# A change to a kernel

A Trainium2 kernel in raw Bass. Each change is traced through the code before it is run; then its result is given, and at the end why.

## The inputs

From the reference program:

~~~python
kernel_name = 'mk_seq_preln_d1_jaxref_r4_24ad5a'
_drawn_inputs = setup_inputs
def setup_inputs(seed: int=0):
    np.random.seed(seed)
    _w = jnp.asarray
    def _L0_attn_setup():
        import jax, jax.numpy as jnp
        import numpy as np
        import math
        DIM = 256
        NUM_HEADS = 16
        HEAD_DIM = DIM // NUM_HEADS
        MAX_BIAS = 8.0
        SCALE = HEAD_DIM ** (-0.5)
        def _alibi_slopes(n):
            def pow2(n):
                start = 2.0 ** (-2.0 ** (-(math.log2(n) - 3)))
                return [start * start ** i for i in range(n)]
            if math.log2(n).is_integer():
                return pow2(n)
            c = 2 ** math.floor(math.log2(n))
            return pow2(c) + _alibi_slopes(2 * c)[0::2][:n - c]
        def _rotate_half(t):
            t1, t2 = jnp.split(t, 2, axis=-1)
            return jnp.concatenate([-t2, t1], axis=-1)
        key = jax.random.key(seed)
        k1, k2, k3, k4 = jax.random.split(key, 4)
        B, N, C = (2, 512, DIM)
        x = jax.random.normal(k1, (B, N, C), dtype=jnp.float32)
        qkv_w = jax.random.normal(k2, (3 * C, C), dtype=jnp.float32) * C ** (-0.5)
        proj_w = jax.random.normal(k3, (C, C), dtype=jnp.float32) * C ** (-0.5)
        proj_b = jax.random.normal(k4, (C,), dtype=jnp.float32) * 0.01
        slopes = jnp.asarray(np.array(_alibi_slopes(NUM_HEADS), dtype=np.float32))
        return {'x': x, 'qkv_w': qkv_w, 'proj_w': proj_w, 'proj_b': proj_b, 'slopes': slopes}
    _L0_attn_in = _L0_attn_setup()
    def _L0_ffn_setup():
        import jax, jax.numpy as jnp
        import numpy as np
        key = jax.random.key(seed)
        k1, k2, k3, k4, k5 = jax.random.split(key, 5)
        d_in, d_out, r = (256, 256, 32)
        x = jax.random.normal(k1, (8, 2048, d_in), dtype=jnp.float32)
        W = jax.random.normal(k2, (d_out, d_in), dtype=jnp.float32) * (1.0 / np.sqrt(d_in))
        b = jax.random.normal(k3, (d_out,), dtype=jnp.float32) * 0.01
        V_r = jax.random.normal(k4, (d_in, r), dtype=jnp.float32) * (1.0 / np.sqrt(d_in))
        C = jax.random.normal(k5, (d_out, r), dtype=jnp.float32) * (1.0 / np.sqrt(r))
        return {'x': x, 'W': W, 'b': b, 'V_r': V_r, 'C': C}
    _L0_ffn_in = _L0_ffn_setup()
    _d = {'L0_attn_x': _L0_attn_in['x'], 'L0_attn_qkv_w': _L0_attn_in['qkv_w'], 'L0_attn_proj_w': _L0_attn_in['proj_w'], 'L0_attn_proj_b': _L0_attn_in['proj_b'], 'L0_attn_slopes': _L0_attn_in['slopes'], 'L0_ffn_W': _L0_ffn_in['W'], 'L0_ffn_b': _L0_ffn_in['b'], 'L0_ffn_V_r': _L0_ffn_in['V_r'], 'L0_ffn_C': _L0_ffn_in['C']}
    _x0 = _d['L0_attn_x']
    _d['L0_attn_x'] = jax.random.normal(jax.random.fold_in(jax.random.key(seed), 1), (32, 512, 256), dtype=_x0.dtype)
    del _x0
    return _d
def setup_inputs(seed=0):
    import zlib
    import numpy as np
    out = dict(_drawn_inputs(seed))
    spreads = {}
    factors = {'L0_attn_proj_b': 6.307, 'L0_ffn_b': 8.0}
    for name, (base, spread) in spreads.items():
        noise = np.random.default_rng([zlib.crc32(name.encode()), seed]).standard_normal(out[name].shape)
        drawn = base * np.exp(spread * noise) if base else spread * noise
        out[name] = jnp.asarray(drawn.astype(out[name].dtype))
    for name, factor in factors.items():
        out[name] = (out[name] * factor).astype(out[name].dtype)
    return out
~~~

## The kernel

This version passes the check below. Parts that the changes do not touch are left out, as marked.

~~~python
from contextlib import ExitStack
import numpy as np
import concourse.bass as bass
from concourse import mybir
F32 = mybir.dt.float32
F32R = mybir.dt.float32r
ALU = mybir.AluOpType
ACT = mybir.ActivationFunctionType
P = 128
NB, N, C = 32, 512, 256
H, D = 16, 16
T = N // P
KC = C // P
HG = 4
G = H // HG
NH = NB * H
R_LORA = 32
MAX_BIAS = 8.0
ROOT_C = float(C) ** 0.5
SCALE = float(D) ** -0.5
EPS = 1e-5
LOWEST = -3.0e38
PARTS = 3
BIAS_ROWS = 4 * (T - 1)
HALF = P // 2
QUARTERS, QUARTER = 4, 32
STEP = PARTS + 1
BIAS_ROW = PARTS
M_ROW = BIAS_ROW + STEP * BIAS_ROWS
M_ROWS = D - BIAS_ROWS
PAIRS = 4
FREE = (T - 1) * P
U_W = FREE + H * N
T_LAG, PV_LAG = 11, 12
QK = ((-24, (2, 1, 1)), (-21, (1, 1, 1, 1)), (-10, (2, 2)), (-4, (2, 1, 1)))
V = ((-8, (2, 2)), (-6, (2, 2)))
PROJ = ((66, (2, 2)), (68, (2, 2)))
FFN = ((82, (2, 2)), (84, (2, 2)))
XT, DEN, X2T = (-26, -25), (63, 64), (79, 80)
ROTATE = (-11, -9, -4, -1)
FIRST_SLOT = -21
SOONER = 6
END_SLOT = (NB - 1) * H + 45
def shape_constants():
    f = np.float32
    inv_freq = (f(1.0) / np.power(f(10000.0), np.arange(0, D, 2, dtype=f) / f(D))).astype(f)
    freqs = (np.arange(N, dtype=f)[:, None] * inv_freq[None, :]).astype(f)
    sin, cos = np.sin(freqs.astype(np.float64)).astype(f), np.cos(freqs.astype(np.float64)).astype(f)
    def rows(first, second):
        a = np.stack([first.T, second.T], 0)
        return np.broadcast_to(a[None, :, :, None, :], (2, 2, D // 2, PAIRS, N)).reshape(P, N).astype(f)
    q = np.arange(P, dtype=f)[:, None]
    before = np.minimum(np.arange(P, dtype=f)[None, :] - q, 0).astype(f)
# ... lines 54 to 58 left out
    for j in range(T - 1):
        later, mine = (pos >= (j + 1) * P).astype(f), (pos // P == j).astype(f)
        for qrow, krow in ((later * (pos - j * P), -mine), (later, mine * (pos - j * P))):
            for part in range(2):
                qpat[r], kpat[r], pick[r, part] = qrow, krow, 1
                r += 1
    assert r == BIAS_ROWS
    kpat[BIAS_ROWS:], pick[BIAS_ROWS:, 0] = -1, 1
    def spread(a):
        return np.broadcast_to(a[None, :, None, :], (2, D, PAIRS, a.shape[-1])).reshape(P, -1)
# ... lines 69 to 82 left out
def layer(nc, x, qkv_w, proj_w, proj_b, slopes, w, wb, v_r, c_r, consts, out):
    ctx = ExitStack()
    with ctx:
        def sb(name, shape, dt=F32):
            return ctx.enter_context(nc.sbuf_tensor(name, shape, dt))
        def ps(name, shape, dt=F32):
            return ctx.enter_context(nc.psum_tensor(name, shape, dt))
        def sem(name):
            return ctx.enter_context(nc.semaphore(name))
# ... lines 92 to 123 left out
        at = sb("at", [P, 2, 2, PAIRS, 2, N], F32R)
# ... lines 125 to 127 left out
        max_t = sb("max_t", [2 * 8, N], F32R)
# ... lines 129 to 134 left out
        x_res = sb("x_res", [P, T, C])
        x1 = sb("x1", [P, T, C])
# ... lines 137 to 140 left out
        ps_misc = ps("ps_misc", [P, 512])
# ... lines 142 to 177 left out
        max_split = sem("max_split")
        max_turned = sem("max_turned")
        max_placed = sem("max_placed")
        t_done = sem("t_done")
        diag_done = sem("diag_done")
        exp_done = sem("exp_done")
        pv_done = sem("pv_done")
        o_copied = sem("o_copied")
        num_placed = sem("num_placed")
        den_placed = sem("den_placed")
        den_done = sem("den_done")
        attn_done = sem("attn_done")
        res_loaded = sem("res_loaded")
        res_biased = sem("res_biased")
        x1_done = sem("x1_done")
        x1_biased = sem("x1_biased")
        x2t_done = sem("x2t_done")
        y_done = sem("y_done")
        stored = sem("stored")
        misc_full = sem("misc_full")
        wld = pt[:, 0, :, :].rearrange("p a b -> p (a b)")
        wq_nat = wld[:, 0:6 * C].rearrange("p (a c) -> p a c", a=6)
        wld2 = pt[:, 1, :, :].rearrange("p a b -> p (a b)")
        proj_nat = wld2[:, 0:512].rearrange("p (a c) -> p a c", a=2)
        proj_turn = x_hat2[:, 0:4, :].rearrange("p a b -> p (a b)")[:, 0:512] \
            .rearrange("p (a k c) -> p a k c", a=2, k=KC)
        w_nat = wld2[:, 512:1024].rearrange("p (a c) -> p a c", a=2)
        vr_nat = wld2[:, 1024:1088].rearrange("p (a c) -> p a c", a=2)
        cr_nat = wld2[:, 1088:1152].rearrange("p (a c) -> p a c", a=2)
        before = wld2[:, 1152:1152 + P]
        q_rows = o_sb[0:2 * D, :, :].rearrange("p a b -> p (a b)")
        q_placed = x_res[0:2 * D, 2:4, :].rearrange("p a b -> p (a b)").bitcast(F32R)
        k_rows = x1[:, 0:2, :].rearrange("p a b -> p (a b)")
        k_whole = [x1[:, 2:4, :].rearrange("p a b -> p (a b)"), k_rows]
        k_high = [num[:, f, :] for f in range(2)]
        k_placed = [attn_t[:, f, :].bitcast(F32R) for f in range(2)]
        picked = junk[:, 0, :].bitcast(F32)[:, 0:2 * PAIRS]
        early_junk = pt[:, 0, :, :].rearrange("p a b -> p (a b)").bitcast(mybir.dt.bfloat16)[:, 0:T * N]             .rearrange("p (a b) -> p a b", a=T)
        vc_t = x_res[0:R_LORA, 0:2, :].rearrange("p a b -> p (a b)")
        flat_t = ps_t[:, :, :].rearrange("p a n -> p (a n)")
        flat_o = ps_o[:, :, :].rearrange("p a n -> p (a n)")
# ... lines 219 to 236 left out
        ]
        full_at, fillings = {}, [0]
        emptied_by = {"s0": (max_done, T * NH), "s1": (max_done, T * NH)}
        def bank_of(kind, b, u):
            if b < NB - 1 or u == 0:
                return "misc"
            return {"den": "s0", "proj": "s1", "x2t": "s0", "ffn": "s1"}.get(kind, "misc")
        def bank_at(kind, b, u):
            bank = bank_of(kind, b, u)
            return ps_misc[:, :] if bank == "misc" else ps_s[:, int(bank[1]), :]
        def batch_at(slot, begin):
            b, off = divmod(slot - begin, H)
            return b if off == 0 and 0 <= b < NB else None
        def sooner_at(slot, begin):
            if slot == H + begin - SOONER:
                return 1
            b = batch_at(slot, begin)
            return None if b == 1 else b
        def group_at(slot, begin):
            gg, off = divmod(slot - begin, HG)
            return gg if off == 0 and 0 <= gg < NB * G else None
        def half_at(slot, begin):
            hb, off = divmod(slot - begin, 8)
            return hb if off == 0 and 0 <= hb < 2 * NB else None
        def due(half, begin, counts=(1,)):
            for i, count in enumerate(counts):
                b, off = divmod(half - begin - i, 2 * H)
                if off == 0 and 0 <= b < NB:
                    return b, range(sum(counts[:i]), sum(counts[:i]) + count)
            return None, ()
        def complete_at(half, begin, counts=(1,)):
            b, off = divmod(half - begin - len(counts) + 1, 2 * H)
            return b if off == 0 and 0 <= b < NB else None
        def chunk_complete(half):
            for c, piece in enumerate(QK):
                b = complete_at(half, *piece)
                if b is not None:
                    return 4 * b + c
            return None
        def chunk_rotated(slot):
            for c, begin in enumerate(ROTATE):
                b = batch_at(slot, begin)
                if b is not None:
                    return 4 * b + c
            return None
        def scores_bank(n, t):
            return ps_t[:, t, :] if n < T_LAG else ps_s[:, t % 2, :]
        def head_at(slot, begin):
            return slot - begin if 0 <= slot - begin < NH else None
        def operand(n, s):
            b, h = divmod(n, H)
            f, i, r = h // 8, h % 8 // 2, h % 2
            return at[r * HALF:(r + 1) * HALF, b % 2, f, i, s, :]
        def chunk_of(cc):
            b, c = divmod(cc, 4)
            return b, c // 2, c % 2
        def tensor_program():
            pe = nc.tensor
            def misc_bank(kind, b=0, u=0):
                bank = bank_of(kind, b, u)
                if bank in emptied_by:
                    emptied, count = emptied_by[bank]
                    pe.wait_ge(emptied, count)
                return bank_at(kind, b, u)
            def misc_filled(matmul, name, emptied, count):
                matmul.then_inc(misc_full, 1)
                fillings[0] += 1
                full_at[name] = fillings[0]
                emptied_by[bank_of(*name) if len(name) == 3 else "misc"] = (emptied, count)
            def turn_tokens(kind, b, kc, src, ready, ready_count, done):
                bank = misc_bank(kind, b, kc)
                if (kind, b, kc) == ("xt", 0, 0):
                    pe.wait_ge(first_xhat, 1)
                else:
                    pe.wait_ge(ready, ready_count)
                for t in range(T):
                    ins = pe.transpose(bank[:, t * P:(t + 1) * P], src[:, t, kc * P:(kc + 1) * P], ident[:, :])
                misc_filled(ins, (kind, b, kc), done, KC * b + kc + 1)
            def project_qk(cc, quarter, bank):
                b, f, s = chunk_of(cc)
                part, kc = divmod(quarter, KC)
                if quarter == 0 and cc % 4 == 0:
                    pe.wait_ge(xt_done, KC * (b + 1))
                columns = slice(part * C, (part + 1) * C)
                for q in range(QUARTERS):
                    col = s * C + f * P + q * QUARTER
                    ins = pe.matmul(bank[q * QUARTER:(q + 1) * QUARTER, columns], wqkv_t[:, kc, col:col + QUARTER],
                                    xt[:, kc, columns], start=(kc == 0), stop=(kc == KC - 1), skip_group_check=True)
                if quarter == 3:
                    misc_filled(ins, ("qk", cc), raw_done, cc + 1)
            def linear(quarter, bank, kind, b, u, src, weight, ready, ready_count, done):
                if u == 0 and quarter == 0:
                    pe.wait_ge(ready, ready_count)
                part, kc = divmod(quarter, KC)
                t = 2 * u + part
                for q in range(QUARTERS):
                    tok = t * P + q * QUARTER
                    ins = pe.matmul(bank[q * QUARTER:(q + 1) * QUARTER, part * C:(part + 1) * C],
                                    src[:, kc, tok:tok + QUARTER], weight[:, kc, :],
                                    start=(kc == 0), stop=(kc == KC - 1), skip_group_check=True)
                if quarter == 3:
                    misc_filled(ins, (kind, b, u), done, 2 * b + u + 1)
            def max_scores(n, t):
                k = T * n + t
                if t == 0 and n == 0:
                    pe.wait_ge(rows_placed, 16 * 3)
                if t == 0 and n == 8:
                    pe.wait_ge(rows_placed, 16 * 5)
                if t == 0 and n % H == 0 and n >= 2 * H:
                    pe.wait_ge(max_cleared, 32 * (n // H - 1))
                if t == 0 and n % 8 == 0:
                    pe.wait_ge(stacked, 16 * PARTS * (n // 8 + 1))
                if n < T_LAG:
                    if k >= T:
                        pe.wait_ge(max_done, k - T + 1)
                elif n > T_LAG or t >= 2:
                    pe.wait_ge(max_done, k - 1)
                pe.matmul(scores_bank(n, t), operand(n, 0)[:, t * P:(t + 1) * P], operand(n, 1),
                          start=True, stop=True).then_inc(s_done, 1)
            def exp_scores(n, j):
                if n % 8 == 0 and j == 0:
                    pe.wait_ge(max_placed, 32 * (n // 8 + 1))
                if n == 0:
                    pe.wait_ge(max_done, T * (T_LAG - 1) + j + 1)
                elif j % 2 == 0:
                    pe.wait_ge(exp_done, 2 * n + j // 2 - 1)
                pe.matmul(ps_t[:, j, :], operand(n, 1)[:, j * P:(j + 1) * P], operand(n, 0),
                          start=True, stop=True).then_inc(t_done, 1)
            def weighted_values(n, j):
                gg, hh = divmod(n, HG)
                b, h = divmod(n, H)
                if h == 0 and j == 0:
                    pe.wait_ge(v_staged, 2 * (b + 1))
# ... lines 370 to 377 left out
                if j == T - 1:
                    ins.then_inc(pv_done, 1)
            def max_rows(hb):
                bank = misc_bank("max")
                pe.wait_ge(max_split, hb + 1)
                for t in range(T):
                    ins = pe.transpose(bank[0:2 * 8, t * P:(t + 1) * P], max2[:, t, :], ident[:, :])
                misc_filled(ins, ("max", hb), max_turned, hb + 1)
            def spread_denominators(b, kc):
                bank = misc_bank("den", b, kc)
                if kc == 0:
                    pe.wait_ge(den_done, 2 * b + 2)
                for t in range(T):
                    for q in range(QUARTERS):
                        ins = pe.matmul(bank[q * QUARTER:(q + 1) * QUARTER, t * P:(t + 1) * P],
                                        spread_den[:, kc, t, q * QUARTER:(q + 1) * QUARTER], den[:, :],
                                        start=True, stop=True, skip_group_check=True)
                misc_filled(ins, ("den", b, kc), attn_done, KC * b + kc + 1)
            def turn_weights():
                pe.wait_ge(weights_loaded, 16 * len(weights))
                for kc in range(KC):
                    for a in range(6):
                        ins = pe.transpose(flat_t[:, (kc * 6 + a) * P:(kc * 6 + a + 1) * P],
                                           wq_nat[:, a, kc * P:(kc + 1) * P], ident[:, :])
                ins.then_inc(qkv_turned, 1)
            def turn_factors(kc):
                for a in range(2):
                    dst = flat_o[0:R_LORA, kc * C + a * P:kc * C + (a + 1) * P]
                    ins = pe.transpose(dst, (vr_nat, cr_nat)[kc][:, a, :], ident[:, :])
                if kc == 1:
                    ins.then_inc(prepared, 1)
            def finish_weights():
                pe.wait_ge(proj_ordered, 1)
                for kc in range(KC):
                    for a in range(2):
                        ins = pe.transpose(ps_s[:, kc, a * P:(a + 1) * P], proj_turn[:, a, kc, :], ident[:, :])
                ins.then_inc(weights_turned, 1)
                pe.wait_ge(prepared, 2)
                for kc in range(KC):
                    for a in range(2):
                        dst = flat_o[:, kc * C + a * P:kc * C + (a + 1) * P]
                        pe.matmul(dst, vc_t[:, kc * P:(kc + 1) * P], vc_t[:, C + a * P:C + (a + 1) * P],
                                  start=True, stop=False)
                        ins = pe.matmul(dst, w_nat[:, a, kc * P:(kc + 1) * P], ident[:, :], start=False, stop=True)
                ins.then_inc(prepared, 1)
            def keep_busy(count):
                for _ in range(count):
                    pe.matmul(ps_t[:, 0, :], ident[:, :], wqkv_t[:, 0, 0:N], start=True, stop=True)
            turn_weights()
            for slot in range(FIRST_SLOT, END_SLOT):
                n, nt, nv = head_at(slot, 0), head_at(slot, T_LAG), head_at(slot, PV_LAG)
                hb = half_at(slot, 8)
                if slot == -12:
                    pe.wait_ge(qkv_scaled, 1)
                if slot == -8:
                    finish_weights()
                if slot == -4:
                    pe.wait_ge(prepared, 5)
                    pe.wait_ge(act_weights, 1)
                if slot == (NB - 1) * H + 28:
                    keep_busy(4)
                if slot == (NB - 1) * H + 35:
                    keep_busy(7)
                if slot == (NB - 1) * H + 41:
                    keep_busy(1)
                for half in range(2):
                    now = 2 * slot + half
                    for t in (2 * half, 2 * half + 1):
                        if n is not None:
# ... lines 447 to 449 left out
                    for u in range(2):
                        b, quarters = due(now, *V[u])
                        for quarter in quarters:
                            if quarter == 0:
                                bank = misc_bank("v", b, u)
                            linear(quarter, bank, "v", b, u, xt, wqkv_t[:, :, 2 * C:3 * C], xt_done, KC * (b + 1),
                                   v_staged)
                        b, quarters = due(now, *PROJ[u])
                        for quarter in quarters:
                            if quarter == 0:
# ... lines 460 to 489 left out
        def vector_program():
            dve = nc.vector
            def scale_qkv_weight():
                dve.wait_ge(qkv_turned, 1)
                for kc in range(KC):
                    for chunk in range(4):
                        col = kc * 3 * C + chunk * P
                        src = flat_t[:, col:col + P].rearrange("p (i x d) -> p x d i", i=PAIRS, d=D // 2)
                        dst = wqkv_t[:, kc, chunk * P:(chunk + 1) * P].rearrange("p (x d i) -> p x d i", i=PAIRS, d=D // 2)
                        dve.tensor_scalar(dst, src, SCALE if chunk < 2 else 1.0, None, ALU.mult)
                for kc in range(KC):
                    ins = dve.tensor_copy(wqkv_t[:, kc, 2 * C:3 * C], flat_t[:, (3 * kc + 2) * C:(3 * kc + 3) * C])
                ins.then_inc(qkv_scaled, 1)
            def slope_parts():
                steps = [0]
                def then(instruction):
                    steps[0] += 1
                    instruction.then_inc(slope_step, 1)
                    dve.wait_ge(slope_step, steps[0])
                def rows_of(f):
                    then(dve.tensor_scalar(k_whole[f], k_rows, slope_of_row[:, f:f + 1], None, ALU.mult))
                    then(dve.tensor_copy(k_high[f].bitcast(F32R), k_whole[f]))
                    then(dve.tensor_tensor(k_whole[f], k_whole[f], k_high[f], ALU.subtract))
                    then(dve.tensor_scalar(k_high[f], k_high[f], pick[:, 0:1], None, ALU.mult))
                    dve.scalar_tensor_tensor(out=k_placed[f], in0=k_whole[f], scalar=pick[:, 1:2], in1=k_high[f],
                                             op0=ALU.mult, op1=ALU.add).then_inc(rows_done, 1)
                then(dve.tensor_scalar(slope8[:, :], slope8[:, :], MAX_BIAS, None, ALU.mult))
                for f in range(2):
# ... lines 518 to 525 left out
            def normalise_last():
                dve.wait_ge(rstd_done2, NB)
                dve.nop(nofuse=True)
                for t in range(2):
                    ins = dve.tensor_scalar(x_hat2[:, t, :], x1[:, t, :], minus_mean[:, 1, t:t + 1],
                                            rstd[:, 1, t:t + 1], ALU.add, ALU.mult)
                ins.then_inc(xhat_done2, 1)
            def row_maximum(n, t):
                hb, hh = divmod(n, 8)
                h, k = n % H, T * n + t
                if hh == 0 and t == 0 and hb >= 2:
                    dve.wait_ge(max_split, hb - 1)
                if n < H and t == 0:
                    dve.wait_ge(alibi_done, h + 1)
                dve.wait_ge(s_done, k + 1)
                dve.nop(nofuse=True)
                off = FREE + h * N - t * P
                unused = early_junk[:, t, :] if n < T_LAG else junk[:, t % 2, :]
                dve.tensor_tensor_reduce(unused, scores_bank(n, t), alibi[:, off:off + N], 1.0, LOWEST,
                                         ALU.add, ALU.max, row_max[:, hb % 2, t, hh:hh + 1]).then_inc(max_done, 1)
            def diagonal_bias(n, pair):
                h = n % H
                dve.wait_ge(t_done, T * n + 2 * pair + 2)
                whole = ps_t[:, :, :]
                blocks = bass.AP(whole.tensor, whole.offset + 2 * pair * (N + P), [[T * N, P], [N + P, 2], [1, P]])
                table = diag[:, :].rearrange("p (o q) -> p o q", o=1).broadcast_to([P, 2, P])
                dve.scalar_tensor_tensor(out=blocks, in0=table, scalar=slope8[:, h:h + 1], in1=blocks,
                                         op0=ALU.mult, op1=ALU.add).then_inc(diag_done, 1)
            def denominators(b, half):
                if half == 0:
                    dve.wait_ge(den_placed, 16 * G * (b + 1))
                mine = slice(half * HALF, (half + 1) * HALF)
                dve.reciprocal(den[0:T * H, mine], den[0:T * H, mine]).then_inc(den_done, 1)
            def divide(b, kc):
                dve.wait_ge(misc_full, full_at["den", b, kc])
                if kc == 0:
                    dve.wait_ge(num_placed, 16 * T * G * (b + 1))
                    if b:
                        dve.wait_ge(x1_done, 2 * b)
                dve.tensor_tensor(attn_t[:, kc, :], bank_at("den", b, kc), num[:, kc, :], ALU.mult).then_inc(attn_done, 1)
            def add_linear(kind, b, u, dst, other, other_ready, done):
                dve.wait_ge(misc_full, full_at[kind, b, u])
                if u == 0:
                    dve.wait_ge(other_ready, b + 1)
                bank = bank_at(kind, b, u)
                two = slice(2 * u, 2 * u + 2)
                dve.tensor_tensor(dst[:, two, :], bank.rearrange("p (t c) -> p t c", t=2),
                                  other[:, two, :], ALU.add).then_inc(done, 1)
            dve.memset(spread_den[T * H:P, :, :, :], 0.0)
            dve.memset(den[T * H:P, :], 0.0)
            dve.memset(alibi[:, 0:U_W // 2], 0.0).then_inc(cleared, 1)
            dve.wait_ge(rows_loaded, 16 * len(rows))
            slope_parts()
            dve.wait_ge(weights_loaded, 16 * len(weights))
            for a in range(2):
                for kc in range(KC):
                    for g in range(2):
                        col = kc * P + g * HALF
                        src = proj_nat[:, a, col:col + HALF].rearrange("p (i d) -> p d i", i=HG)
                        dst = proj_turn[:, a, kc, g * HALF:(g + 1) * HALF].rearrange("p (d i) -> p d i", i=HG)
                        ins = dve.tensor_copy(dst, src)
            ins.then_inc(proj_ordered, 1)
            dve.wait_ge(prepared, 1)
            dve.tensor_copy(vc_t, flat_o[0:R_LORA, :]).then_inc(prepared, 1)
# ... lines 590 to 602 left out
            for s in range(2):
                dve.tensor_tensor(halves[:, s, 0, :], rope_a[:, s, :], swapped[:, s, :], ALU.add).then_inc(high_done, 1)
            for s in range(2):
                dve.tensor_tensor(rope_a[:, s, :], rope_a[:, s, :], swapped[:, s, :], ALU.add).then_inc(qk_done, 1)
            for s in range(2):
                dve.wait_ge(qk_done, s + 1)
                dve.tensor_tensor(halves[:, s, 1, :], rope_a[:, s, :], halves[:, s, 0, :].bitcast(F32),
                                  ALU.subtract).then_inc(low_done, 1)
            for slot in range(FIRST_SLOT, END_SLOT):
                n, nt = head_at(slot, 0), head_at(slot, T_LAG)
                for half in range(2):
                    if n is not None:
                        row_maximum(n, 2 * half)
                        row_maximum(n, 2 * half + 1)
                    for part in range(2):
                        b = batch_at(slot, (29, 30)[part])
                        if b is not None and half == 1 - part:
                            denominators(b, part)
                    now = 2 * slot + half
                    for kc in range(KC):
                        b = complete_at(now, DEN[kc])
                        if b is not None:
                            divide(b, kc)
                    for u in range(2):
                        b = complete_at(now, *PROJ[u])
                        if b is not None:
                            add_linear("proj", b, u, x1, x_res, res_biased, x1_done)
                        b = complete_at(now, *FFN[u])
                        if b is not None:
                            add_linear("ffn", b, u, y, y, x1_biased, y_done)
                    if nt is not None:
                        diagonal_bias(nt, half)
                if slot == (NB - 1) * H + 37:
                    normalise_last()
        def scalar_program():
            act = nc.scalar
            def copy_turned(kind, b, kc, dst, done):
                act.wait_ge(misc_full, full_at[kind, b, kc])
                act.activation(dst[:, kc, :], bank_at(kind, b, kc), ACT.Copy, scale=ROOT_C).then_inc(done, 1)
            def take_mean(b, t):
                if t == 0:
                    act.wait_ge(x_loaded, 16 * (b + 1))
                    if b >= 4:
                        act.wait_ge(stored, 16 * (b - 3))
                act.activation(x_hat[:, t, :], x_in[:, t, :], ACT.Copy, scale=-1.0 / C,
                               accum_out=minus_mean[:, 0, t:t + 1]).then_inc(mean_done, 1)
            def take_squares(b, t):
                act.wait_ge(mean_done, T * b + t + 1)
                act.activation(x_hat[:, t, :], x_in[:, t, :], ACT.Square, bias=minus_mean[:, 0, t:t + 1],
                               accum_out=squares[:, 0, t:t + 1]).then_inc(squares_done, 1)
            def take_mean2(b, t):
                if t % 2 == 0:
                    act.wait_ge(x1_done, 2 * b + t // 2 + 1)
                act.activation(x_hat2[:, t, :], x1[:, t, :], ACT.Copy, scale=-1.0 / C,
                               accum_out=minus_mean[:, 1, t:t + 1]).then_inc(mean_done2, 1)
            def take_squares2(b, t):
                act.wait_ge(mean_done2, T * b + t + 1)
                act.activation(x_hat2[:, t, :], x1[:, t, :], ACT.Square, bias=minus_mean[:, 1, t:t + 1],
                               accum_out=squares[:, 1, t:t + 1]).then_inc(squares_done2, 1)
            def place_v(b, u):
                act.wait_ge(misc_full, full_at["v", b, u])
                if b >= 2:
                    act.wait_ge(pv_done, H * (b - 1))
                dst = v_one[:, b % 2, 2 * u:2 * u + 2, :, :].rearrange("p t h e -> p (t h) e")[:, :, 0:D]
                act.copy(dst, ps_misc[:, :].rearrange("p (x d) -> p x d", d=D)).then_inc(v_staged, 1)
            def place_max(hb, r):
                b, f = divmod(hb, 2)
                row = r * HALF + M_ROW
                dst = at[row:row + STEP + 1:STEP, b % 2, f, :, 0, :]
                act.wait_ge(max_turned, hb + 1)
                act.dma_start(dst.bitcast(F32), max_t[8 * r:8 * r + 8, :].bitcast(F32)).then_inc(max_placed, 16)
            def empty_bank(now):
                slot, half = divmod(now, 2)
                hb = half_at(slot, 8)
                if hb is not None and half == 1:
                    act.wait_ge(misc_full, full_at["max", hb])
                    if hb:
                        act.wait_ge(max_placed, 32 * hb)
                    act.copy(max_t[:, :], ps_misc[0:2 * 8, :]).then_inc(max_turned, 1)
                cc = chunk_complete(now)
                if cc is not None:
                    act.wait_ge(misc_full, full_at["qk", cc])
                    if cc:
                        act.wait_ge(rope_done, cc)
                    act.copy(raw[:, :], ps_misc[:, :]).then_inc(raw_done, 1)
                for u in range(2):
                    b = complete_at(now, *V[u])
                    if b is not None:
                        place_v(b, u)
                for kc in range(KC):
                    b = complete_at(now, XT[kc])
                    if b is not None:
                        copy_turned("xt", b, kc, xt, xt_done)
                    b = complete_at(now, X2T[kc])
                    if b is not None:
                        if kc == 0:
                            act.wait_ge(xhat_done, min(b + 4, NB))
                        copy_turned("x2t", b, kc, x2t, x2t_done)
            def exponentials(n, pair):
                h = n % H
                act.wait_ge(diag_done, 2 * n + pair + 1)
                if pair == 0 and n >= 2:
                    act.wait_ge(pv_done, n - 1)
                act.activation(pt[:, h % 2, 2 * pair:2 * pair + 2, :], ps_t[:, 2 * pair:2 * pair + 2, :],
                               ACT.Exp).then_inc(exp_done, 1)
# ... lines 708 to 711 left out
            for slot in range(FIRST_SLOT, END_SLOT):
# ... lines 713 to 727 left out
                    take_squares(b, 3)
                b = batch_at(slot, 34)
                if b is not None:
                    take_mean2(b, 0)
                    take_mean2(b, 1)
                b = batch_at(slot, 36)
                if b is not None:
                    take_mean2(b, 2)
                    take_mean2(b, 3)
                if nt is not None:
                    exponentials(nt, 0)
                hb = half_at(slot, 9)
                if hb is not None:
                    place_max(hb, 1)
                empty_bank(2 * slot + 1)
                b = sooner_at(slot, -19)
                if b:
                    take_squares(b, 0)
                b = sooner_at(slot, -18)
                if b:
                    take_mean(b, 3)
                    take_squares(b, 2)
                b = batch_at(slot, 34)
                if b is not None:
                    take_squares2(b, 0)
# ... lines 753 to 755 left out
                    take_squares2(b, 2)
                    take_squares2(b, 3)
                gg = group_at(slot, PV_LAG + 3)
                if gg is not None:
                    act.wait_ge(pv_done, HG * (gg + 1))
                    if gg:
                        act.wait_ge(num_placed, 16 * T * gg)
                        act.wait_ge(den_placed, 16 * gg)
                    act.copy(o_sb[:, :, :], ps_o[:, :, :]).then_inc(o_copied, 1)
                if nt is not None:
                    exponentials(nt, 1)
                hb = half_at(slot, 8)
                if hb is not None:
                    place_max(hb, 0)
        def pool_program():
            pool = nc.gpsimd
            def over_channels(column):
                return column.rearrange("p (t o) -> p t o", o=1).broadcast_to([P, T, C])
            def deviation(b, ln, ready, veps, done):
                pool.wait_ge(ready, T * (b + 1))
                pool.tensor_tensor(var_eps[:, ln, :], squares[:, ln, :], eps[:, :], ALU.add).then_inc(veps, 1)
                pool.wait_ge(veps, b + 1)
                pool.tensor_tensor(rstd[:, ln, :], var_eps[:, ln, :], minus_half[:, :], ALU.pow).then_inc(done, 1)
            def centre(b, ln, src, dst, ready, done):
                pool.wait_ge(ready, b + 1)
                pool.tensor_tensor(dst[:, :, :], src[:, :, :], over_channels(minus_mean[:, ln, :]),
                                   ALU.add).then_inc(done, 1)
            def normalise(b, ln, dst, ready, done):
                pool.wait_ge(ready, b + 1)
                pool.tensor_tensor(dst[:, :, :], dst[:, :, :], over_channels(rstd[:, ln, :]),
                                   ALU.mult).then_inc(done, 1)
            def deviation1(b):
                deviation(b, 0, squares_done, veps_done, rstd_done)
            def centre1(b):
                centre(b, 0, x_in, x_hat, rstd_done, centred)
            def normalise1(b):
                normalise(b, 0, x_hat, centred, xhat_done)
            def normalise2(b):
                deviation(b, 1, squares_done2, veps_done2, rstd_done2)
                if b < NB - 1:
                    centre(b, 1, x1, x_hat2, rstd_done2, centred2)
                    normalise(b, 1, x_hat2, centred2, xhat_done2)
                else:
                    pool.wait_ge(rstd_done2, NB)
                    pool.tensor_tensor(x_hat2[:, 2:4, :], x1[:, 2:4, :], over_channels(minus_mean[:, 1, :])[:, 2:4, :],
                                       ALU.add).then_inc(centred2, 1)
                    pool.wait_ge(centred2, NB)
                    pool.tensor_tensor(x_hat2[:, 2:4, :], x_hat2[:, 2:4, :], over_channels(rstd[:, 1, :])[:, 2:4, :],
                                       ALU.mult).then_inc(xhat_done2, 1)
            def over_tokens(bias):
                return bias[:, :].rearrange("p (o c) -> p o c", o=1).broadcast_to([P, T, C])
            def split_max(hb):
                pool.wait_ge(max_done, 8 * T * (hb + 1))
                if hb:
                    pool.wait_ge(max_turned, hb)
                one = ones[:, :].rearrange("p (a b c) -> p a b c", a=1, b=1).broadcast_to([P, T, 2, PAIRS])
                src = row_max[:, hb % 2, :, :].rearrange("p t (i r) -> p t r i", r=2)
                dst = max2[:, :, :].rearrange("p t (r e i) -> p t r e i", r=2, e=2)
                pool.tensor_tensor(dst[:, :, :, 0, :].bitcast(F32R), src, one, ALU.mult).then_inc(max_high, 1)
                pool.wait_ge(max_high, hb + 1)
                pool.tensor_tensor(dst[:, :, :, 1, :], src, dst[:, :, :, 0, :], ALU.subtract).then_inc(max_split, 1)
            pool.memset(minus_half[:, :], -0.5)
            pool.memset(eps[:, :], C * EPS)
# ... lines 819 to 823 left out
            for kc in range(KC):
# ... lines 825 to 827 left out
                pool.tensor_tensor(x_hat[:, :, mine], x_in[:, :, mine], over_channels(minus_mean[:, 0, :])[:, :, mine],
                                   ALU.add).then_inc((first_centred, centred)[kc], 1)
                pool.wait_ge((first_centred, centred)[kc], 1)
                pool.tensor_tensor(x_hat[:, :, mine], x_hat[:, :, mine], over_channels(rstd[:, 0, :])[:, :, mine],
                                   ALU.mult).then_inc((first_xhat, xhat_done)[kc], 1)
            pool.wait_ge(tables_loaded, 16 * len(tables))
            for slot in range(FIRST_SLOT, END_SLOT):
# ... lines 835 to 885 left out
                if b is not None:
                    pool.wait_ge(res_loaded, 16 * (b + 1))
                    pool.tensor_tensor(x_res[:, :, :], x_res[:, :, :], over_tokens(proj_bias), ALU.add) \
                        .then_inc(res_biased, 1)
        def sync_program():
            sp = nc.sync
            def stack(hb, part, q_low, k_low):
                b, f = divmod(hb, 2)
                whole = halves[:, :, :, :]
                src = bass.AP(whole.tensor, whole.offset + q_low * N,
                              [[4 * N, P], [(2 + k_low - q_low) * N, 2], [1, N]]).bitcast(F32)
                sp.dma_start(at[part::STEP, b % 2, f, :, :, :].bitcast(F32).rearrange("x i s n -> x (i s) n"), src) \
                    .then_inc(stacked, 16)
            def clear_max(b):
                zeros = no_max.rearrange("x (o n) -> x o n", o=1).broadcast_to([M_ROWS, KC * PAIRS, N])
                for r in range(2):
                    row = r * HALF + M_ROW
                    dst = at[row:(r + 1) * HALF:STEP, b % 2, :, :, 0, :].bitcast(F32)
                    sp.dma_start(dst.rearrange("x f i n -> x (f i) n"), zeros).then_inc(max_cleared, 16)
            def place_fourth_rows(f):
                fourth = at[BIAS_ROW::STEP, :, :, :, :, :].bitcast(F32)
                sp.wait_ge(rows_done, f + 1)
                if f == 0:
                    sp.dma_start(fourth[:, :, :, :, 0, :].rearrange("x b f i n -> x (b f i) n"),
                                 q_placed.bitcast(F32).rearrange("x (o n) -> x o n", o=1)
                                 .broadcast_to([2 * D, 2 * KC * PAIRS, N])).then_inc(rows_placed, 16)
                for buf in range(2):
                    sp.dma_start(fourth[:, buf, f, :, 1, :], k_placed[f].bitcast(F32)).then_inc(rows_placed, 16)
            sp.dma_start(x_in[:, :, :], x[0].rearrange("(t p) c -> p t c", p=P)).then_inc(x_loaded, 16)
            for dst, src in rows:
                sp.dma_start(dst, src).then_inc(rows_loaded, 16)
            for dst, src in weights:
                sp.dma_start(dst, src).then_inc(weights_loaded, 16)
            for dst, src in tables:
                sp.dma_start(dst, src).then_inc(tables_loaded, 16)
            for slot in range(FIRST_SLOT, END_SLOT):
                if slot == FIRST_SLOT + 1:
                    b = 1
                else:
                    b = batch_at(slot, -21)
                if b and (b > 1 or slot < -H):
                    sp.wait_ge(xhat_done, b)
                    if b >= 4:
                        sp.wait_ge(y_done, 2 * (b - 3))
                    sp.dma_start(x_in[:, :, :], x[b].rearrange("(t p) c -> p t c", p=P)).then_inc(x_loaded, 16)
                if slot == FIRST_SLOT + 1:
                    place_fourth_rows(0)
                b = batch_at(slot, 43)
                if b is not None:
                    sp.wait_ge(y_done, 2 * (b + 1))
                    sp.dma_start(out[b].rearrange("(t p) c -> p t c", p=P), y[:, :, :]).then_inc(stored, 16)
                b = batch_at(slot, 22)
                if b is not None:
                    if b:
                        sp.wait_ge(x1_done, 2 * b)
                    sp.dma_start(x_res[:, :, :], x[b].rearrange("(t p) c -> p t c", p=P)).then_inc(res_loaded, 16)
                gg = group_at(slot, PV_LAG + 4)
                if gg is not None:
                    b, g = divmod(gg, G)
                    if b:
                        sp.wait_ge(attn_done, KC * b)
                    sp.wait_ge(o_copied, gg + 1)
                    sp.dma_start(den[g * T * HG:(g + 1) * T * HG, :], o_sb[D::32, :, :]).then_inc(den_placed, 16)
                    for t in range(T):
                        sp.dma_start(num[(g % 2) * HALF:(g % 2 + 1) * HALF, g // 2, t * P:(t + 1) * P],
                                     o_sb[32 * t:32 * t + D, :, :]).then_inc(num_placed, 16)
                hb = half_at(slot, -8)
                if hb is not None:
                    sp.wait_ge(turned_done, 2 * hb + 2)
                    if hb:
                        sp.wait_ge(qk_done, 2 * hb)
                    for r in range(2):
                        for e in range(2):
                            row, other = r * HALF + e * 32, r * HALF + (1 - e) * 32
                            sp.dma_start(swapped[row:row + 32, :, :], rope_b[other:other + 32, :, :]) \
                                .then_inc(swap_done, 16)
                hb = half_at(slot, -6)
                if hb is not None:
                    if hb >= 4:
                        sp.wait_ge(t_done, T * 8 * (hb - 3))
                    sp.wait_ge(high_done, 2 * hb + 2)
                    stack(hb, 0, 0, 0)
                b = batch_at(slot, -5)
                if b is not None and b >= 2:
                    sp.wait_ge(t_done, T * H * (b - 1))
                    clear_max(b)
                hb = half_at(slot, -4)
                if hb is not None:
                    sp.wait_ge(low_done, 2 * hb + 2)
                    stack(hb, 1, 1, 0)
                    stack(hb, 2, 0, 1)
                    if hb == 0:
                        place_fourth_rows(1)
            sp.wait_ge(stored, 16 * NB)
        tensor_program()
        vector_program()
# ... lines 982 to 984 left out
_INS = ["L0_attn_x", "L0_attn_qkv_w", "L0_attn_proj_w", "L0_attn_proj_b", "L0_attn_slopes",
        "L0_ffn_W", "L0_ffn_b", "L0_ffn_V_r", "L0_ffn_C"]
def kernel(**inputs):
# ... lines 988 to 993 left out
    for name in _INS:
        a = _np.ascontiguousarray(inputs[name])
        arrays[f"in_{name}_dram"] = a
        args.append(nc.dram_tensor(f"in_{name}_dram", a.shape, _mybir.dt.from_np(a.dtype),
                                   kind="ExternalInput").ap())
    for name, a in shape_constants().items():
        a = _np.ascontiguousarray(a)
        arrays[f"const_{name}_dram"] = a
        consts[name] = nc.dram_tensor(f"const_{name}_dram", a.shape, _mybir.dt.from_np(a.dtype),
                                      kind="ExternalInput").ap()
    out = nc.dram_tensor("out_dram", (NB, N, C), _mybir.dt.float32, kind="ExternalOutput").ap()
# ... lines 1005 to 1008 left out
~~~

## The check

Each version is built for the chip and then run in the instruction-level simulator with its race detector on. The run must end, and the outputs must be finite and agree with the reference within bounds. A version can fail by a data race, a semaphore race, a deadlock, NaN or inf, wrong values, a read of memory that it has not written, or a refusal by the build. The simulator fills memory that was never written with NaN and refuses most reads of bytes that still belong to an earlier tile.

## Change 1, to the kernel above

~~~diff
--- before.py
+++ after.py
@@ -189,6 +189,7 @@
         attn_done = sem("attn_done")
         res_loaded = sem("res_loaded")
         res_biased = sem("res_biased")
+        proj_begun = sem("proj_begun")
         x1_done = sem("x1_done")
         x1_biased = sem("x1_biased")
         x2t_done = sem("x2t_done")
@@ -334,8 +335,10 @@
                     ins = pe.matmul(bank[q * QUARTER:(q + 1) * QUARTER, part * C:(part + 1) * C],
                                     src[:, kc, tok:tok + QUARTER], weight[:, kc, :],
                                     start=(kc == 0), stop=(kc == KC - 1), skip_group_check=True)
+                if quarter == 1 and kind == "proj":
+                    ins.then_inc(proj_begun, 1)
                 if quarter == 3:
-                    misc_filled(ins, (kind, b, u), done, 2 * b + u + 1)
+                    misc_filled(ins, (kind, b, u), done, (2 * b + u + 1) * (2 if kind == "proj" else 1))
             def max_scores(n, t):
                 k = T * n + t
                 if t == 0 and n == 0:
@@ -561,8 +564,18 @@
                 if kc == 0:
                     dve.wait_ge(num_placed, 16 * T * G * (b + 1))
                     if b:
-                        dve.wait_ge(x1_done, 2 * b)
+                        dve.wait_ge(x1_done, T * b)
                 dve.tensor_tensor(attn_t[:, kc, :], bank_at("den", b, kc), num[:, kc, :], ALU.mult).then_inc(attn_done, 1)
+            def add_projected(b, u, part):
+                if part == 0:
+                    dve.wait_ge(proj_begun, 2 * b + u + 1)
+                else:
+                    dve.wait_ge(misc_full, full_at["proj", b, u])
+                t = 2 * u + part
+                if t == 0:
+                    dve.wait_ge(res_biased, b + 1)
+                dve.tensor_tensor(x1[:, t, :], bank_at("proj", b, u)[:, part * C:(part + 1) * C], x_res[:, t, :],
+                                  ALU.add).then_inc(x1_done, 1)
             def add_linear(kind, b, u, dst, other, other_ready, done):
                 dve.wait_ge(misc_full, full_at[kind, b, u])
                 if u == 0:
@@ -624,9 +637,9 @@
                         if b is not None:
                             divide(b, kc)
                     for u in range(2):
-                        b = complete_at(now, *PROJ[u])
+                        b, quarters = due(now, *PROJ[u])
                         if b is not None:
-                            add_linear("proj", b, u, x1, x_res, res_biased, x1_done)
+                            add_projected(b, u, quarters[0] // 2)
                         b = complete_at(now, *FFN[u])
                         if b is not None:
                             add_linear("ffn", b, u, y, y, x1_biased, y_done)
@@ -651,8 +664,7 @@
                 act.activation(x_hat[:, t, :], x_in[:, t, :], ACT.Square, bias=minus_mean[:, 0, t:t + 1],
                                accum_out=squares[:, 0, t:t + 1]).then_inc(squares_done, 1)
             def take_mean2(b, t):
-                if t % 2 == 0:
-                    act.wait_ge(x1_done, 2 * b + t // 2 + 1)
+                act.wait_ge(x1_done, T * b + t + 1)
                 act.activation(x_hat2[:, t, :], x1[:, t, :], ACT.Copy, scale=-1.0 / C,
                                accum_out=minus_mean[:, 1, t:t + 1]).then_inc(mean_done2, 1)
             def take_squares2(b, t):
@@ -937,7 +949,7 @@
                 b = batch_at(slot, 22)
                 if b is not None:
                     if b:
-                        sp.wait_ge(x1_done, 2 * b)
+                        sp.wait_ge(x1_done, T * b)
                     sp.dma_start(x_res[:, :, :], x[b].rearrange("(t p) c -> p t c", p=P)).then_inc(res_loaded, 16)
                 gg = group_at(slot, PV_LAG + 4)
                 if gg is not None:
~~~

### Trace

1. The hunks in order.
- Semaphore hunk: adds the name `proj_begun`.
- `linear`: the last matmul of quarter 1 of a "proj" filling increments `proj_begun`. The emptied count for "proj" becomes `(2 * b + u + 1) * 2` on `x1_done`.
- `divide`: the guard on `attn_t` goes from `2 * b` to `T * b`.
- New `add_projected`: reads half the columns of the projection bank (`ps_misc` or `ps_s[:, 1, :]`) and `x_res[:, t, :]`, writes `x1[:, t, :]`, and increments `x1_done`.
- Vector loop: calls it at every due half instead of once at the complete half.
- `take_mean2`: waits for `T * b + t + 1` for each t.
- sync: the reload of `x_res` waits for `T * b`.

2. Schedule of the producer. `PROJ = ((66, (2, 2)), (68, (2, 2)))`. For b=0, u=0, `due(66, 66, (2,2))` gives i=0 and quarters 0,1. `due(67, ...)` gives i=1 and quarters 2,3. Halves 68 and 69 serve u=1. In `linear`, `part, kc = divmod(quarter, KC)`, so quarters 0,1 fill columns 0:256 (part 0) and quarters 2,3 fill 256:512 (part 1). The bank is 512 fp32 = 2 KiB, so both parts lie in one bank. Each part writes all four 32-partition quadrants.

3. Schedule of the consumer. At half 66 `quarters[0] // 2` is 0, and at half 67 it is 1. When nothing is due, `due` returns `None, ()`, and the test on `b` comes before `quarters[0]`, so no index fails. t = 2u + part runs 0, 1, 2, 3 at halves 66 to 69. The slice `part * C:(part + 1) * C` matches what `linear` wrote for tile t.

4. Counts on `x1_done`. There are four increments per batch, all from the Vector engine in queue order. For b=0: the u=0 filling is emptied at 2 and the u=1 filling at 4. For b=15, u=1: (30+2)*2 = 64 = 4*16. For b=31, u=1: 128 = 4*32. `divide` at b=1 waits for 4, and so does the `x_res` reload at b=1. `take_mean2(31, 3)` waits for 128. The printed counts agree. Other waits on `x1_done` could be in the omitted part of `pool_program`; no judgement rests on them.

5. Counts on `proj_begun`. One increment comes per (b, u), when quarter is 1. The wait is `2 * b + u + 1`: 1, 2 for b=0, 31, 32 for b=15 and 63, 64 for b=31. There is a single producer, and the Trainium skill (TensorE page) states that matmuls complete in program order. An increment attached to the matmul is therefore a real completion signal for quarters 0 and 1. The bytes of part 0 are finished when the Vector engine reads them.

6. Can the earlier wait hang? At half 66 the Vector engine needs PE's half 66. PE needs `attn_done` there, which comes from `divide` at halves 63 and 64 of DEN, earlier in the Vector queue. PE also passes scores of the same half, whose waits are on earlier maxima. `res_biased` is still awaited before t=0, but one half sooner. Its producer's slot is in omitted lines; from the printed part no cycle appears. At slot 34 (half 68) `take_mean2(b, 0)` and `(b, 1)` need tiles added at halves 66 and 67. Slot 36 needs halves 68 and 69. No cycle.

7. Operands. The add takes one PSUM input, `bank_at(...)[:, 0:256]`, and one SBUF input `x_res[:, t, :]`, with output in SBUF. All are fp32 of shape [128, 256] and start at partition 0. This is legal for the Vector engine. No buffer grows.

8. Does anything hold PE's quarters 2 and 3 back until the part 0 read has ended? `misc_bank` is called only `if quarter == 0`, as the V branch prints, and the PROJ branch has the same test printed. `linear` itself waits only for `u == 0 and quarter == 0`. So quarter 2 brings no wait of its own, and `emptied_by` is consulted only before the next filling. The old code held the read until `misc_full` from quarter 3, when PE had left the bank. The new part 0 read starts at `proj_begun`, while PE has quarters 2 and 3 of the same bank ahead.

9. Could some other wait of PE order it indirectly? Take b=0, slot 33, n=33. The Vector queue in half 66 is: `row_maximum(33, 0)`, `row_maximum(33, 1)`, then `add_projected(0, 0, 0)`, then `diagonal_bias(22, 0)`.
- PE in half 67: `max_scores(33, 2)` waits for `max_done` >= k-1 = 133, which is the maximum of (33, 0). `max_scores(33, 3)` waits for 134, the maximum of (33, 1). Both precede the add in the Vector queue and so do not imply it.
- `exp_scores(22, 2)` waits for `exp_done` >= 44, which is both pairs of head 21. Their diagonals were in slot 32, also before the add.
- `weighted_values` for head 21 has waits partly in omitted lines; the exponentials of head 21 are again from slot 32.

None of the printed waits is met only after the add.

10. The last batch removes even these. b=31 is due at slot 31*16 + 33 = 529. NH is 512, so n=529, nt=518 and nv=517 are all out of range. PE has no score, exponential or value matmuls between the two halves. Its `keep_busy` calls are at slots 524, 531 and 537. Quarters 2 and 3 follow quarters 0 and 1 with no printed wait between. The signal `proj_begun` releases the Vector read of `ps_misc` columns 0:256 just as PE writes columns 256:512. For u=1 the same happens in `ps_s[:, 1, :]`.

11. Do disjoint columns make this harmless? The bytes are disjoint, and the `start=True` of quarter 2 clears only the bits, not the data, so part 0's finished values would stand. But the Trainium skill (PSUM page) says a TensorE write and a VectorE read in one bank and quadrant at the same time are a collision error even at disjoint columns, and colliding readers mostly get wrong data. PE's four column blocks cover every quadrant that the [128, 256] read covers, so the quadrants do not save it. The accesses need an order per bank and have none.

12. Remaining places. `x_res` is reloaded only after all four adds of the batch. `attn_t` is rewritten only after `T * b`, meaning all projections of the earlier batch were read out. The next filling of the misc bank waits for both adds. These close on their own waits.

13. Weighing. Counts, indices and operands are sound, and no hang is visible. One fault remains: the Vector engine reads the first half of a projection bank while PE may write its second half, in every batch, and in the last batch back to back. The forecast is a data race in the form of a PSUM bank conflict, first possible at slot 33 of batch 0. The remaining doubt is whether the detector compares banks or only bytes.

Verdict before the run: it fails with a data race (chance of passing: 14 in 100).

### Result

The version failed with a data race.

~~~text
PsumBankConflict: PSUM bank conflict (core 0): DVE READ(ps_misc) and the earlier PE WRITE(ps_misc) both use PSUM bank 7, partitions 0-31, and nothing orders them: the earlier instruction is PE instruction #973 and engine DVE is only synchronized with PE instructions through #956.
Prior Instruction I-1314 :  PE Matmult out=[dt.float32@ps_misc_set+256:[[512, 32], [1, 256]]] in=[dt.float32@proj_t_set+256:[[512, 128], [1, 256]], dt.float32@attn_t_set+640:[[1024, 128], [1, 32]]] start_tensor_calc=False stop_tensor_calc=True tile_size=(128, 32) tile_position=(0, 0) 
Current Instruction I-25241 : DVE TensorTensor wait:S[res_biased]>=1 out=[dt.float32@x1_set:[[1024, 128], [1, 256]]] in=[dt.float32@ps_misc_set:[[512, 128], [1, 256]], dt.float32@x_res_set:[[1024, 128], [1, 256]]] op=AluOpType.add  update:S[x1_done]++1
~~~

## Trying a fix

Steps 8 and 9 found this fault. PE #973, the first matmul of quarter 3 (columns 256 onward), and the DVE read that increments `x1_done` share bank 7, while DVE is synchronized only through #956. Quarter 2 must wait for the part 0 read.

~~~diff
--- before.py
+++ after.py
@@ -327,4 +327,6 @@
                     misc_filled(ins, ("qk", cc), raw_done, cc + 1)
             def linear(quarter, bank, kind, b, u, src, weight, ready, ready_count, done):
+                if kind == "proj" and quarter == 2:
+                    pe.wait_ge(x1_done, T * b + 2 * u + 1)
                 if u == 0 and quarter == 0:
                     pe.wait_ge(ready, ready_count)
~~~

The count `T * b + 2 * u + 1` is reached by the part 0 add, so quarters 2 and 3 follow that read in both banks, the last batch included. That add needs only matmuls of the earlier half and `res_biased`, so no printed cycle appears. The new risk is a left-out pool line: a wait there that holds `res_biased` back, or one on `x1_done` with the old count. Both seem unlikely, so passing is likely. Chance of passing: 86 in 100.

The patched version passed the check.

The pass confirms that the new wait orders PE's quarters 2 and 3 after the part 0 read, with no deadlock; the patched version was not run on a chip. The patch cures the fault. It gives up the overlap of that read with PE's second half, and keeps the split adds. "Quarter 2 must wait" is too strong: a read held until `misc_full` also orders them. The forecast guessed at left-out pool lines; neither feared wait failed this run.

## Why change 1 failed

The deciding rule is in the Trainium skill's PSUM page: a TensorE write and a VectorE read in one bank and quadrant collide even at disjoint columns, with error 1004 and mostly wrong data read. Before the change, `add_linear` waited on `misc_full` from quarter 3, so PE had finished filling the bank before the read began. A chip would be harmed whenever the two overlap in time; not run.

The trace in hindsight. Steps 8 and 11 decided it, and both hold. Step 9's counts recompute: 133 and 134 for `max_done`, 44 for `exp_done`. So do step 4's 64 and 128 and step 10's 529, 518 and 517.

The first result settles step 13's doubt: the detector compares banks and partitions, not only bytes. It also confirms batch 0, and that no left-out line orders the pair. Step 8 leaned on the PROJ branch, whose body is left out after `if quarter == 0:`. Step 9 left the waits of `weighted_values` open. Step 6 left open in which slot `res_biased` is produced; the patched version ends with PE held behind the add that awaits it, so that wait closes no cycle. Its pass also bears out the finer `x1_done` counts of step 4.

To carry over. When a change lets a Vector or Scalar read of a PSUM bank start after part of its filling, check that the read and PE's remaining writes to that bank and those quadrants are ordered, one way or the other; disjoint columns do not separate them.
